# A change to a kernel

A Trainium2 kernel in raw Bass. Each change is traced through the code before it is run; then its result is given, and at the end why.

## The inputs

From the reference program:

~~~python
kernel_name = 'mk_perceiver_d1_seqx_r2_7d2ef6'
~~~

The reference program's inputs, by name, type and shape:

~~~text
x: float32 [8, 64, 512]
ctx_768: float32 [8, 1601, 384]
L0_xattn_Wq: float32 [512, 512]
L0_xattn_bq: float32 [512]
L0_xattn_Wk: float32 [512, 384]
L0_xattn_bk: float32 [512]
L0_xattn_Wv: float32 [512, 384]
L0_xattn_bv: float32 [512]
L0_xattn_Wo: float32 [512, 512]
L0_xattn_bo: float32 [512]
L0_attn_Wq: float32 [512, 512]
L0_attn_bq: float32 [512]
L0_attn_Wk: float32 [512, 512]
L0_attn_bk: float32 [512]
L0_attn_Wv: float32 [512, 512]
L0_attn_bv: float32 [512]
L0_attn_Wo: float32 [512, 512]
L0_attn_bo: float32 [512]
L0_ffn_Wg: float32 [8, 512]
L0_ffn_We: float32 [8, 512, 512]
L0_ffn_be: float32 [8, 512]
~~~

## The kernel

This version passes the check below. Parts that the changes do not touch are left out, as marked.

~~~python
from contextlib import ExitStack
import concourse.bass as bass
from concourse import mybir
ALU = mybir.AluOpType
ACT = mybir.ActivationFunctionType
AX = mybir.AxisListType
F32 = mybir.dt.float32
F16 = mybir.dt.float16
U32 = mybir.dt.uint32
P = 128
B, NQ, D = 8, 64, 512
NKV, DC = 1601, 384
H = 16
HD = D // H
E = 8
KD = D // P
KC = DC // P
NCH = 4
CH = -(-NKV // NCH)
NPAD = NCH * CH - NKV
TP = NCH * CH
NT = -(-NKV // P)
LAST = NKV - (NT - 1) * P
TT = B * NQ // P
NP = H // 2
RING = 4
# ... lines 27 to 33 stand in the diff
    with ExitStack() as ctx:
        def sb(name, shape, dt=F32):
            return ctx.enter_context(nc.sbuf_tensor(name, shape, dt))
        def sem(name):
            return ctx.enter_context(nc.semaphore(name))
        banks = ctx.enter_context(nc.psum_tensor("banks", [P, NCH + RING, 512], F32))
        scores, ring = banks[:, 0:NCH, :], banks[:, NCH:, :]
        ctx_raw = sb("ctx_raw", [P, KC * TP])
        raw = ctx_raw[:].rearrange("p (k t) -> p k t", k=KC)
        ctx_hi = sb("ctx_hi", [P, 2, KC, TP], F16)
        ctx_lo = sb("ctx_lo", [P, 2, KC, TP], F16)
        kw, vw = KD * TP // 2, NT * D // 2
        kv_mem = sb("kv_mem", [P, 2 * kw + 2 * vw])
        kx = kv_mem[:, 0:2 * kw].bitcast(F16).rearrange("p (g t) -> p g t", g=NP)
        vx = kv_mem[:, 2 * kw:2 * (kw + vw)].bitcast(F16).rearrange("p (t g h f) -> p t g h f", t=NT, g=NP, h=2)
        wkv_hi = sb("wkv_hi", [P, 2, KC, D], F16)
        wkv_lo = sb("wkv_lo", [P, 2, KC, D], F16)
        q_all = sb("q_all", [P, 2, KD, TT * P], F16)
        e_mem = sb("e_mem", [P, 2, KD, D], F16)
# ... lines 53 to 59 stand in the diff
        zt_hi = sb("zt_hi", [P, KD, TT * P], F16)
        zt_lo = sb("zt_lo", [P, KD, TT * P], F16)
        w_mem = sb("w_mem", [P, 2, KD, D], F16)
        wq_raw = kv_mem[:, 0:KD * D].rearrange("p (k n) -> p k n", k=KD)
        wk_raw = o_all[:].rearrange("p b n -> p (b n)")[:, 0:KC * D].rearrange("p (k n) -> p k n", k=KC)
        wv_raw = probs[:, 0:KC * D].rearrange("p (k n) -> p k n", k=KC)
        stages = [ctx_raw[:, i * KD * D:(i + 1) * KD * D].rearrange("p (k n) -> p k n", k=KD) for i in range(2)]
# ... lines 67 to 76 left out
        def late(words, since=0):
            at[0] = max(at[0], since) + words
            assert at[0] <= 2 * kw + 2 * vw
            return kv_mem[:, at[0] - words:at[0]]
# ... lines 81 to 83 left out
        va = [late(VA) for _ in range(2)]
        assert at[0] <= kw
        rows = late(TT * D, kw).rearrange("p (t n) -> p t n", t=TT)
        va += [late(VA) for _ in range(2)]
        v_aug = [v.rearrange("p (c f) -> p c f", c=KD) for v in va]
        bd = late(4 * KD * (P + 4), 2 * kw).rearrange("p (b c f) -> p b c f", b=4, c=KD)
        phi_q = late(KD * TT * P).rearrange("p (c t) -> p c t", c=KD)
        phi_k = o_all[:].rearrange("p b n -> p (b n)").rearrange("p (t n) -> p t n", t=TT)
        zden = probs[:, 0:TT * H].rearrange("p (t h) -> p t h", t=TT)
# ... lines 93 to 105 stand in the diff
        bvs = sb("bvs", [P, 2, 2])
        cst = sb("cst", [P, 2 * P + E])
        ident, blocks, rev = cst[:, 0:P], cst[:, P:2 * P], cst[:, 2 * P:]
        stats = sb("stats", [P, TT, 6])
        mv = sb("mv", [P, TT, 2])
        veps = sb("veps", [P, TT])
        half = sb("half", [P, 1])
        rstd = sb("rstd", [P, TT])
# ... lines 114 to 119 left out
        o_low = sb("o_low", [P, 2 * HD])
        raw_in = [sem(f"raw_in{k}") for k in range(KC)]
        x_in = [sem(f"x_in{t}") for t in range(TT)]
        small_in, wq_in, wk_in, wv_in = (sem(n) for n in ("small_in", "wq_in", "wk_in", "wv_in"))
        ctx_hi_ok, ctx_lo_ok = sem("ctx_hi_ok"), sem("ctx_lo_ok")
        w_hi_ok, w_lo_ok = sem("w_hi_ok"), sem("w_lo_ok")
        setup_ok = sem("setup_ok")
        ctx_lo_first = sem("ctx_lo_first")
        half_ok, bias_ok = sem("half_ok"), sem("bias_ok")
        ln_step = sem("ln_step")
        rstd_ok = sem("rstd_ok")
        xn_ok = sem("xn_ok")
# ... lines 132 to 142 stand in the diff
            hf = 1 if g < 4 else 0
            jobs = [("k", 2 * hf + r // 2, 2 * (r % 2)), ("k", 2 * hf + r // 2, 2 * (r % 2) + 1)]
# ... lines 145 to 151 stand in the diff
        wg_ok = sem("wg_ok")
        ot_full, ot_hi_ok, ot_ok = sem("ot_full"), sem("ot_hi_ok"), sem("ot_ok")
        xb_ok = sem("xb_ok")
        wo_full, x_ok = sem("wo_full"), sem("x_ok")
        zt_full, zt_hi_ok, zt_ok = sem("zt_full"), sem("zt_hi_ok"), sem("zt_ok")
        ones_ok = sem("ones_ok")
        k_full, v_full, q_full, v_out = sem("k_full"), sem("v_full"), sem("q_full"), sem("v_out")
        lin_ok, neg_ok, ex_ok, phi_ok = sem("lin_ok"), sem("neg_ok"), sem("ex_ok"), sem("phi_ok")
        kv_full, bd_ok, f_full, den_ok, z_ok, a_ok = (sem(n) for n in ("kv_full", "bd_ok", "f_full", "den_ok", "z_ok", "a_ok"))
        lg_full, gate_step, d_ok, e_ok, cw_ok, cwt_full, cwt_ok, be_full, be_ok = (
            sem(n) for n in ("lg_full", "gate_step", "d_ok", "e_ok", "cw_ok", "cwt_full", "cwt_ok", "be_full", "be_ok"))
        moe_full, acc_ok, out_ok = sem("moe_full"), sem("acc_ok"), sem("out_ok")
        SPLIT = 4
        ORDER = [(B - 2, g) for g in (4, 5, 6, 7)] + [(B - 1, g) for g in (0, 1, 2, 4)]
        WSTEPS = {at_step: divmod(i, 2) for i, at_step in enumerate(ORDER)}
        PLACES = (3, 4)
        FINAL = {3: [("ot", 0), ("ot", 1)] + fillers(3) + [("wo", 0)], 4: [("zt", 0), ("wo", 1), ("kk", 0)],
                 5: [("zt", 1), ("vv", 0), ("kk", 1)], 6: [("vv", 1), ("q2", 0)], 7: [("q2", 1)]}
        WITH_HI = ("k", "v", "ot", "zt")
        def jobs_of(g, final):
# ... lines 172 to 178 stand in the diff
            n_final += 1
        N0_LAST = (B - 1) * PER_B + PRE
        def after_final(job):
            return N0_LAST + final_at[job] + 1
        NW = len(w_slots)
        ODD = 4
        def norm_stats(dve, t, n):
            nc.vector.bn_stats(stats[:, t, :], xs[:, t, :]).then_inc(ln_step, 1)
            dve.wait_ge(ln_step, 3 * n + 1)
            nc.vector.bn_aggr(mv[:, t, :], stats[:, t, :]).then_inc(ln_step, 1)
            dve.wait_ge(ln_step, 3 * n + 2)
            nc.vector.tensor_scalar(veps[:, t:t + 1], mv[:, t, 1:2], EPS, None, ALU.add).then_inc(ln_step, 1)
        def norm_rows(dve, t, n):
            dve.wait_ge(rstd_ok, n + 1)
            nc.vector.tensor_scalar(xn[:, t, :], xs[:, t, :], mv[:, t, 0:1], rstd[:, t:t + 1],
                                    ALU.subtract, ALU.mult).then_inc(xn_ok, 1)
        def zt_low(t, bank):
            s = slice(t * P, (t + 1) * P)
            return nc.vector.tensor_tensor(zt_lo[:, :, s], bank.rearrange("p (k t) -> p k t", k=KD), zt_hi[:, :, s],
                                           ALU.subtract)
        def split_mm(dst, lhs, rhs, first=True, last=True):
            n = len(lhs) * 3
            i = 0
            for (lh, ll), (rh, rl) in zip(lhs, rhs):
                for a, b in P3:
                    mm = nc.tensor.matmul(dst, (lh, ll)[a], (rh, rl)[b],
# ... lines 205 to 223 stand in the diff
                    sp.dma_start(stages[(NW + p) % 2], we[bass.ds(j * 2 + (2 + p), 1)].rearrange("o p k n -> (o p) k n")).then_inc(st_in[(NW + p) % 2], 16)
            for t in range(TT):
                sp.wait_ge(acc_ok, E * TT + t + 1)
                sp.dma_start(out[t], xs[:, t, :]).then_inc(out_ok, 16)
            sp.wait_ge(out_ok, 16 * TT)
        def slot_of(i):
            return w_slots[i] if i < NW else e_slots[(i - NW) % 2]
        def weight_hi_part(act, w, hf):
            act.wait_ge(st_in[w % 2], 16 * (w // 2 + 1))
            k = slice(2 * hf, 2 * hf + 2)
            nc.scalar.mul(slot_of(w)[0][:, k, :], stages[w % 2][:, k, :], WS).then_inc(hi2_ok, 1)
        def weight_lo_part(dve, w, hf):
# ... lines 236 to 239 left out
            if hf:
                d.then_inc(lo2_ok, 1)
        def scale_stage(act, w):
            act.wait_ge(st_in[w % 2], 16 * (w // 2 + 1))
            nc.scalar.mul(stages[w % 2], stages[w % 2], WS).then_inc(scaled_ok, 1)
        def scaled_hi(act, w):
            act.wait_ge(scaled_ok, w - SPLIT + 1)
            nc.scalar.copy(slot_of(w)[0], stages[w % 2]).then_inc(hi2_ok, 1)
        def scaled_lo(pool, w):
            pool.wait_ge(lo2_ok, w)
            pool.wait_ge(hi2_ok, w + 1 + SPLIT)
            hi, lo = slot_of(w)
            nc.gpsimd.tensor_tensor(lo, stages[w % 2], hi, ALU.subtract).then_inc(lo2_ok, 1)
        def weight_lo(dve, i, n):
# ... lines 254 to 282 stand in the diff
            return mm
        def zt_by(w, t, bank):
            s = slice(t * P, (t + 1) * P)
            return split_mm(bank, [(zt_hi[:, k, s], zt_lo[:, k, s]) for k in range(KD)],
                            [(w[0][:, k, :], w[1][:, k, :]) for k in range(KD)])
        def ot_transposes(bg, hf, bank):
            for b in range(4):
                mm = nc.tensor.transpose(bank[:, b * P:(b + 1) * P], o_all[:, bg * 4 + b, hf * P:(hf + 1) * P], ident)
            return mm
# ... lines 292 to 297 left out
        def queries(tp, i, bank):
            s = slice(tp * 256, tp * 256 + 256)
            for c in (2 * i, 2 * i + 1):
                mm = split_mm(bank[:, (c % 2) * 256:(c % 2) * 256 + 256],
# ... lines 302 to 304 left out
        def final_job_tensor(pe, job, bank):
# ... lines 306 to 321 left out
            pe.wait_ge(ring_free, after_final(("zt", i)))
            return zt_by(w_slots[1 if kind == "kk" else 2], i, dst)
        def tail_tensor(pe):
            def kv(b):
# ... lines 326 to 331 left out
                for c in range(KD):
                    mm = nc.tensor.matmul(banks[:, ODD + 2 * (b % 2) + c // 2, (c % 2) * (P + 1):(c % 2 + 1) * (P + 1)],
                                          phi_k[r:r + 64, t, c * P:(c + 1) * P], v_aug[t][r:r + 64, c, :], start=True, stop=True)
                mm.then_inc(kv_full, 1)
            def numerators(t):
# ... lines 337 to 340 left out
                elif t == 2:
                    pe.wait_ge(v_out, 2)
                elif t == 3:
                    pe.wait_ge(a_ok, 2)
                for b in (2 * t, 2 * t + 1):
                    r = 64 * (b % 2)
                    for c in range(KD):
                        mm = nc.tensor.matmul(banks[r:r + 64, 2 * (t % 2) + c // 2, (c % 2) * (P + 4):(c % 2 + 1) * (P + 4)],
# ... lines 349 to 354 stand in the diff
                ot_transposes(1, i, banks[:, i, :]).then_inc(ot_full, 1)
            kv(1)
            for i in range(2):
                pe.wait_ge(ot_ok, i + 1)
                mm = ot_by_wo(2, banks[:, 2, :], i)
            mm.then_inc(wo_full, 1)
            ot_by_wo(3, banks[:, 3, :]).then_inc(wo_full, 1)
            kv(2)
            kv(3)
            for t in (2, 3):
                pe.wait_ge(xn_ok, TT + t + 1)
                rows_to_zt(t, banks[:, t, :]).then_inc(zt_full, 1)
            numerators(0)
            for t in (2, 3):
                pe.wait_ge(zt_ok, t - 1)
                zt_by(w_slots[1], t, banks[:, t, :]).then_inc(k_full, 1)
            pe.wait_ge(bd_ok, 4)
            for i in range(2):
                queries(1, i, banks[:, ODD + i, :]).then_inc(q_full, 1)
            pe.wait_ge(a_ok, 1)
            for t in (2, 3):
                zt_by(w_slots[2], t, banks[:, t - 2, :]).then_inc(v_full, 1)
# ... lines 377 to 391 left out
            for t in range(TT):
                if t < 2:
                    pe.wait_ge(a_ok, 3 + t)
                    rows_to_zt(2 + t, banks[:, ODD + 2 + t, :]).then_inc(zt_full, 1)
                pe.wait_ge(zt_ok, 2 + t + 1)
                zt_by(w_slots[4], t, banks[:, t, :]).then_inc(wo_full, 1)
                if t == 2:
                    normed(0)
            def first_expert(t):
                pe.wait_ge(zt_ok, 2 + TT + t + 1)
                zt_by(e_slots[0], t, banks[:, ODD + t, :]).then_inc(moe_full, 1)
            normed(1)
            pe.wait_ge(lo2_ok, NW + 1)
# ... lines 405 to 408 left out
            pe.wait_ge(wg_ok, 2)
            pe.wait_ge(x_ok, 2 + TT)
            for t in range(TT):
                pe.wait_ge(zt_ok, 2 + TT + t + 1)
                s = slice(t * P, (t + 1) * P)
                split_mm(banks[:, 0, t * E:(t + 1) * E], [(zt_hi[:, k, s], zt_lo[:, k, s]) for k in range(KD)],
                         [(wg_hl[:, 0, k, :], wg_hl[:, 1, k, :]) for k in range(KD)]).then_inc(lg_full, 1)
            first_expert(2)
            first_expert(3)
            pe.wait_ge(cw_ok, 1)
# ... lines 419 to 429 stand in the diff
            with pe.Fori(1, E // 2) as j:
                for p in range(2):
                    pe.wait_ge(lo2_ok, j * 2 + (NW + 1 + p))
                    for t in range(TT):
                        pe.wait_ge(acc_ok, j * 8 + (4 * p + t + 1))
                        zt_by(e_slots[p], t, banks[:, 4 * p + t, :]).then_inc(moe_full, 1)
# ... lines 436 to 446 left out
        def tail_scalar(act):
            for i in range(2):
                act.wait_ge(ot_full, i + 1)
                ot_high(1, i, banks[:, i, :]).then_inc(ot_hi_ok, 1)
# ... lines 451 to 453 left out
            for t in (2, 3):
                act.wait_ge(zt_full, n + 1)
                zt_high(t, banks[:, t, :]).then_inc(zt_hi_ok, 1)
# ... lines 457 to 461 left out
            for t in 2 * list(range(TT)):
                act.wait_ge(zt_full, n + 1)
                zt_high(t, banks[:, ODD + t, :]).then_inc(zt_hi_ok, 1)
                n += 1
# ... lines 466 to 472 stand in the diff
                    i = NW + 2 + p
                    act.wait_ge(st_in[i % 2], j * 16 + 16 * (i // 2 + 1))
                    nc.scalar.mul(slot_of(i)[0], stages[i % 2], WS).then_inc(hi2_ok, 1)
        def ot_low(bg, hf, bank):
# ... lines 477 to 497 left out
        def feature(dve, m, dst):
# ... lines 499 to 502 left out
            nc.vector.scalar_tensor_tensor(dst, a, 0.0, b, ALU.max, ALU.add).then_inc(phi_ok, 1)
        def final_job_vector(dve, job, bank):
            kind, i = job
            src = ring[:, bank, :]
# ... lines 507 to 513 stand in the diff
            elif kind == "kk":
                linear_rows(i, src, 1).then_inc(ring_free, 1)
                dve.wait_ge(ring_free, done)
                minimum(i)
            elif kind == "vv":
                values(i, src).then_inc(ring_free, 1)
            else:
                dve.wait_ge(phi_ok, i + 1)
                linear_columns(2 + i, i, src).then_inc(ring_free, 1)
                dve.wait_ge(ring_free, done)
                minimum(2 + i)
        def tail_vector(dve):
# ... lines 526 to 528 left out
            for i in range(2):
                dve.wait_ge(ot_hi_ok, i + 1)
                ot_low(1, i, banks[:, i, :]).then_inc(ot_ok, 1)
            for i in range(2):
                feature(dve, 2 + i, phi_q[:, 2 * i:2 * i + 2, 0:256])
            def norm_all(tiles, n0, c0, scale):
                for i, t in enumerate(tiles):
                    dve.wait_ge(wo_full, c0 + i + 1)
                    add_rows(t, banks[:, t, :], scale).then_inc(x_ok, 1)
# ... lines 538 to 586 left out
            def queries_in(i):
                dve.wait_ge(q_full, i + 1)
                dve.wait_ge(phi_ok, 5 + i)
                linear_columns(6 + i, i, banks[:, ODD + i, :]).then_inc(lin_ok, 1)
                dve.wait_ge(lin_ok, 3 + i)
                minimum(6 + i)
            def values_in(t):
                dve.wait_ge(v_full, t - 1)
                values(t, banks[:, t - 2, :]).then_inc(v_out, 1)
# ... lines 596 to 607 left out
            attention_rows(1)
            block_diagonal(6)
            block_diagonal(7)
            attention_rows(2)
# ... lines 612 to 618 stand in the diff
                dve.wait_ge(x_ok, 2 + t + 1)
            for t in range(TT - 1):
                added(t)
                if t == 2:
# ... lines 623 to 626 left out
                elif t == 1:
# ... lines 628 to 636 left out
            for t in range(TT):
                dve.wait_ge(moe_full, t + 1)
                nc.vector.scalar_tensor_tensor(xs[:, t, :], banks[:, ODD + t, :], lg[:, 14, t, 0:1], xs[:, t, :],
                                               ALU.mult, ALU.add).then_inc(acc_ok, 1)
            for t in range(TT):
                dve.wait_ge(be_full, t + 1)
                dve.wait_ge(acc_ok, t + 1)
                nc.vector.tensor_tensor(xs[:, t, :], banks[:, t, :], xs[:, t, :], ALU.add).then_inc(acc_ok, 1)
# ... lines 645 to 661 left out
        def gating(dve):
# ... lines 663 to 671 left out
            first, second, delta, ex, den, w1, w2 = (gate[:, i, :] for i in range(7))
# ... lines 673 to 699 left out
        def first_high(act, landed, src, parts):
            act.wait_ge(landed, 16)
            nc.scalar.mul(parts[0], src, WS).then_inc(w_hi_ok, 1)
        def first_low(dve, src, parts, n):
            dve.wait_ge(w_hi_ok, n + 1)
            nc.vector.scalar_tensor_tensor(parts[1], src, WS, parts[0], ALU.mult, ALU.subtract).then_inc(w_lo_ok, 1)
        @block.sync
        def _(sp):
            for t in range(TT):
                sp.dma_start(xs[:, t, :], x[:, t, :]).then_inc(x_in[t], 16)
            sp.dma_start(cst[:], consts).then_inc(small_in, 16)
            sp.dma_start(braw[:, 0, :], bq).then_inc(small_in, 16)
            sp.dma_start(braw[:, 1, :], bk).then_inc(small_in, 16)
            sp.dma_start(braw[:, 2, :], bq2).then_inc(small_in, 16)
            sp.dma_start(bvr[:], bvp).then_inc(small_in, 16)
            sp.dma_start(wq_raw, wq).then_inc(wq_in, 16)
            sp.dma_start(wk_raw, wk).then_inc(wk_in, 16)
            for k in range(KC):
                sp.dma_start(raw[:, k, :], ctxt[0, :, k, :]).then_inc(raw_in[k], 16)
            sp.dma_start(wv_raw, wv).then_inc(wv_in, 16)
            for k in range(KC):
                if k:
                    sp.wait_ge(ctx_lo_ok, k)
# ... lines 723 to 739 stand in the diff
            for t in range(TT):
                pool.wait_ge(ln_step, 3 * t + 3)
                if t == 0:
                    pool.wait_ge(half_ok, 1)
# ... lines 744 to 755 stand in the diff
                _, c, n = job
                t = slice(n * CH, (n + 1) * CH)
                return split_mm(ring[:, bank, 0:CH],
                                [(wkv_hi[:, 0, k, c * P:(c + 1) * P], wkv_lo[:, 0, k, c * P:(c + 1) * P]) for k in range(KC)],
                                [(ctx_hi[:, par, k, t], ctx_lo[:, par, k, t]) for k in range(KC)])
            _, hf, t0, nt = job
            f = slice(hf * 256, hf * 256 + 256)
            for i in range(nt):
                m = P if t0 + i < NT - 1 else LAST
                t = slice((t0 + i) * P, (t0 + i) * P + m)
                mm = split_mm(ring[0:m, bank, i * 256:(i + 1) * 256],
# ... lines 767 to 769 left out
        def pair_scores(g, par, n):
            for i, q in enumerate((qcur_hi, qcur_lo)):
                mm = nc.tensor.matmul(scores[:, n, 0:CH], q[:, par, g, :], kx[:, g, n * CH:(n + 1) * CH],
# ... lines 773 to 775 left out
        def _(pe):
            pe.wait_ge(small_in, 16 * 5)
            for t in range(TT):
                pe.wait_ge(xn_ok, t + 1)
                for k in range(KD):
                    mm = nc.tensor.transpose(ring[:, t, k * P:(k + 1) * P], xn[:, t, k * P:(k + 1) * P], ident)
                mm.then_inc(ring_full, 1)
            def q_products(c, parts, first, last):
                i, todo = 0, [(k, a, b) for a, b in parts for k in range(KD)]
                for k, a, b in todo:
                    mm = nc.tensor.matmul(scores[:, c, :], w_mem[:, a, k, c * P:(c + 1) * P], (zt_hi, zt_lo)[b][:, k, :],
# ... lines 787 to 796 left out
            for c in range(KD):
                q_products(c, P3[1:], False, True).then_inc(ring_full, 1)
                n += 1
            pe.wait_ge(ctx_lo_first, 1)
            pe.wait_ge(ctx_lo_ok, KC - 1)
            pe.wait_ge(w_lo_ok, 3)
            for g in range(4, 8):
                if g == 7:
                    pe.wait_ge(q_ok, 1)
                    pe.wait_ge(ring_free, n - 4)
                    for m in range(NCH):
                        mm = pair_scores(0, 0, m)
                    mm.then_inc(s_full, 1)
                for job in fillers(g):
                    if g == 4 and job[0] == "v":
                        pe.wait_ge(w_lo_ok, 4)
                    pe.wait_ge(ring_free, n - RING + 1)
                    project(job, 0, n % RING).then_inc(ring_full, 1)
                    n += 1
            def batch(i, par, final):
                n0 = i * PER_B + PRE
                n = 0
                for g in range(NP):
                    nxt_par, nxt_g = (par, g + 1) if g < NP - 1 else (1 - par, 0)
                    more = not (final and g == NP - 1)
# ... lines 822 to 840 stand in the diff
                        pe.wait_ge(ring_free, n0 + (n - RING + 1))
                        if job[0] in ("k", "v"):
                            mm = project(job, par if g < 4 else 1 - par, n % RING)
                        else:
# ... lines 845 to 856 stand in the diff
                    mm.then_inc(ring_full, 1)
                    n += 1
                return n
            with pe.Fori(0, TT - 1) as j:
                for par in (0, 1):
                    batch(j * 2 + par, par, False)
            batch(B - 2, 0, False)
            n = batch(B - 1, 1, True)
            tail_tensor(pe)
        def hi_job(job, bank):
# ... lines 867 to 870 left out
            if job[0] == "k":
                _, c, n = job
                for i in range(2):
                    r = slice(64 * i, 64 * i + 64)
                    a = nc.scalar.activation(kx[r, 2 * c + i, n * CH:(n + 1) * CH], ring[r, bank, 0:CH],
                                             ACT.Identity, bias=bqk[r, 1, c:c + 1])
                return a
            _, hf, t0, nt = job
# ... lines 879 to 885 stand in the diff
                                 accum_out=psums[:, par:par + 1]).then_inc(exp_ok, 1)
        @block.scalar
        def _(act):
            for t in range(TT):
                if t == TT - 1:
                    first_high(act, wq_in, wq_raw[:, 0:2], (w_mem[:, 0, 0:2], w_mem[:, 1, 0:2]))
                act.wait_ge(ring_full, t + 1)
                nc.scalar.copy(zt_hi[:, :, t * P:(t + 1) * P], ring[:, t, :].rearrange("p (k t) -> p k t", k=KD)).then_inc(hi_ok, 1)
# ... lines 894 to 896 left out
            for k in range(KC):
                act.wait_ge(raw_in[k], 16)
                nc.scalar.copy(ctx_hi[:, 0, k, :], raw[:, k, :]).then_inc(ctx_hi_ok, 1)
            act.wait_ge(bias_ok, 1)
            for c in range(KD):
                if c == 2:
                    first_high(act, wv_in, wv_raw, (wkv_hi[:, 1], wkv_lo[:, 1]))
                act.wait_ge(ring_full, n + 1)
                nc.scalar.activation(q_all[:, 0, c, :], scores[:, c, :], ACT.Identity,
                                     bias=bqk[:, 0, c:c + 1]).then_inc(hi_ok, 1)
# ... lines 907 to 913 stand in the diff
                    n += 1
            def batch(i, par, final, wb=None):
# ... lines 916 to 926 stand in the diff
                        if job[0] in WITH_HI:
                            act.wait_ge(ring_full, n0 + (n + 1))
                            hi_job(job, n % RING).then_inc(hi_ok, 1)
# ... lines 930 to 935 stand in the diff
                            elif g == 7:
                                scaled_hi(act, SPLIT)
                    for m in {4: [0], 5: [1], 6: [2], 7: [3]}.get(g, ()) if final else ():
                        feature_exp(act, m)
                    n += 1
            with act.Fori(0, TT - 1) as j:
                for par in (0, 1):
                    batch(j * 2 + par, par, False)
# ... lines 944 to 946 left out
        def lo_job(job, bank):
# ... lines 948 to 959 left out
            _, hf, t0, nt = job
# ... lines 961 to 976 left out
        def place_queries(par, b, parts=(0, 1)):
# ... lines 978 to 990 left out
        def _(dve):
# ... lines 992 to 999 left out
            nc.vector.tensor_scalar(bqk[:], braw[:, 0:2, :], WS, None, ALU.mult).then_inc(bias_ok, 1)
            for t in range(TT):
                if t == TT - 1:
                    first_low(dve, wq_raw[:, 0:2], (w_mem[:, 0, 0:2], w_mem[:, 1, 0:2]), 0)
                dve.wait_ge(hi_ok, t + 1)
                zt_low(t, ring[:, t, :]).then_inc(ring_free, 1)
# ... lines 1006 to 1008 left out
            nc.vector.tensor_tensor(ctx_lo[:, 0, 0, :], raw[:, 0, :], ctx_hi[:, 0, 0, :], ALU.subtract).then_inc(ctx_lo_first, 1)
# ... lines 1010 to 1012 left out
            for c in range(KD):
                if c == 2:
                    first_low(dve, wv_raw, (wkv_hi[:, 1], wkv_lo[:, 1]), 3)
                dve.wait_ge(hi_ok, n + 1)
                nc.vector.scalar_tensor_tensor(q_all[:, 1, c, :], scores[:, c, :], bqk[:, 0, c:c + 1],
                                               q_all[:, 0, c, :], ALU.add, ALU.subtract).then_inc(ring_free, 1)
# ... lines 1019 to 1024 stand in the diff
                for job in fillers(g):
                    dve.wait_ge(hi_ok, n + 1)
                    lo_job(job, n % RING).then_inc(ring_free, 1)
                    n += 1
            pair_norm(dve, 0, 1)
            def batch(i, par, final, wb=None):
                n0, h0 = i * PER_B + PRE, i * PER_B_HI + PRE
                n = h = 0
# ... lines 1033 to 1044 stand in the diff
                    if final and g == 4:
                        for t in range(2):
                            d = nc.vector.memset(v_aug[t][:, :, P:P + 1], 1.0)
                        d.then_inc(ones_ok, 1)
                    for m, job in enumerate(jobs_of(g, final)):
                        if job[0] in WITH_HI:
                            dve.wait_ge(hi_ok, h0 + (h + 1))
                            lo_job(job, n % RING).then_inc(ring_free, 1)
                            h += 1
                        else:
                            dve.wait_ge(ring_full, n0 + (n + 1))
# ... lines 1056 to 1063 left out
                        if m == 0 and g < KC and not final:
                            ctx_high(dve, g, 1 - par, i * 16 + 32)
                        if m == 0 and g in PLACES and not final:
                            p = PLACES.index(g)
                            d = place_queries(1 - par, i + 1, (p,))
                            if p == 1:
                                d.then_inc(q_ok, 1)
                        if m == 0 and (wb, g) in WSTEPS:
# ... lines 1072 to 1080 stand in the diff
                                            ALU.mult).then_inc(o_low_ok, 1)
                    dve.wait_ge(o_low_ok, i * NP + (g + 1))
                    for s in range(2):
                        r, f = slice(64 * s, 64 * s + 64), slice(HD * s, HD * s + HD)
# ... lines 1085 to 1091 stand in the diff
                    batch(j * 2 + par, par, False)
            batch(B - 2, 0, False, B - 2)
            batch(B - 1, 1, True, B - 1)
            tail_vector(dve)
_INS = ["x", "ctxt", "wq", "wk", "wv", "wop", "bq", "bk", "bvp", "bo",
        "wq2", "wk2", "wv2", "wo2", "bq2", "bk2", "bv2", "bo2", "wg", "we", "be", "consts"]
# ... lines 1098 to 1136 left out
~~~

## The check

Each version is built for the chip and then run in the instruction-level simulator with its race detector on. The run must end, and the outputs must be finite and agree with the reference within bounds. A version can fail by a data race, a semaphore race, a deadlock, NaN or inf, wrong values, a read of memory that it has not written, or a refusal by the build. The simulator fills memory that was never written with NaN and refuses most reads of bytes that still belong to an earlier tile. The race detector takes semaphore waits and drains, with what follows from them, as order. Queue order serves between TensorE's matmuls and transposes, except in the row-tile case below; on another engine it does not order a compute instruction's write after an earlier compute instruction's read, whatever the distance. It also counts as data races, when nothing orders them, two engines on one PSUM bank and 32-partition quadrant, reads included; two matmuls from different row tiles of one tiling mode into one bank and quadrant; and two Pool instructions in which different Q7 cores both read or both write the same 16 partitions, the cores being counted from each operand's start partition. A wait on an engine's compute instruction covers its earlier compute instructions. Most reads of SBUF or PSUM bytes last written under another tensor's name are refused, padding included.

## Change 1, to the kernel above

~~~diff
--- before.py
+++ after.py
@@ -27,7 +27,6 @@
 WS = 16.0
 SCALE = 1.0 / float(HD) ** 0.5
 EPS = 1e-5
-GROUPS = [(0, 4), (4, 4), (8, 4), (12, 1)]
 VJOBS = [(0, 2), (2, 2), (4, 2), (6, 1), (7, 2), (9, 1), (10, 2), (12, 1)]
 def perceiver_kernel(nc, x, ctxt, wq, wk, wv, wop, bq, bk, bvp, bo,
                      wq2, wk2, wv2, wo2, bq2, bk2, bv2, bo2, wg, we, be, consts, out):
@@ -53,7 +52,9 @@
         qcur_hi = sb("qcur_hi", [P, 2, NP, P], F16)
         qcur_lo = sb("qcur_lo", [P, 2, NP, P], F16)
         probs = sb("probs", [P, TP])
-        pt_hi = sb("pt_hi", [P, NT, P], F16)
+        p_hi = sb("p_hi", [P, NT * P], F16)
+        p_lo = sb("p_lo", [P, NT * P], F16)
+        pt_hi = sb("pt_hi", [P, 2, NT, P], F16)
         pt_lo = sb("pt_lo", [P, NT, P], F16)
         o_all = sb("o_all", [P, B, NP * HD])
         xs = sb("xs", [P, TT, D])
@@ -93,13 +94,14 @@
         zinv = probs[:, TT * H:2 * TT * H].rearrange("p (t h) -> p t h", t=TT)
         ot_hi, ot_lo = (q_all[:, i].rearrange("p (h s) t -> p h s t", h=2) for i in range(2))
         rowb = sb("rowb", [P, 4, D])
-        be_sb = sb("be_sb", [E, D])
-        wg_raw = sb("wg_raw", [P, KD, E])
-        wg_hl = sb("wg_hl", [P, 2, KD, E], F16)
-        lg = sb("lg", [P, 16, TT, E])
-        m8 = sb("m8", [P, TT, 8])
-        gate = sb("gate", [P, 8, TT])
-        cwt = sb("cwt", [E, TT, P])
+        be_sb = ctx_raw[0:E, 2 * KD * D:2 * KD * D + D]
+        behind = 2 * KD * D + D
+        wg_raw = ctx_raw[:, behind:behind + KD * E].rearrange("p (k e) -> p k e", k=KD)
+        wg_hl = ctx_raw[:, behind + KD * E:behind + 2 * KD * E].bitcast(F16).rearrange("p (h k e) -> p h k e", h=2, k=KD)
+        lg = late(16 * TT * E).rearrange("p (i t e) -> p i t e", i=16, t=TT)
+        m8 = late(TT * 8).rearrange("p (t e) -> p t e", t=TT)
+        gate = late(8 * TT).rearrange("p (i t) -> p i t", i=8)
+        cwt = late(TT * P)[0:E].rearrange("e (t p) -> e t p", t=TT)
         bqk = sb("bqk", [P, 2, KD])
         braw = sb("braw", [P, 3, KD])
         bvr = sb("bvr", [P, 2, 2])
@@ -132,11 +134,15 @@
         ring_full, hi_ok, ring_free = sem("ring_full"), sem("hi_ok"), sem("ring_free")
         s_full, s_max, mx_ok, exp_ok = sem("s_full"), sem("s_max"), sem("mx_ok"), sem("exp_ok")
         o_low_ok = sem("o_low_ok")
+        p_hi_ok, p_lo_ok = sem("p_hi_ok"), sem("p_lo_ok")
+        pt_hi_in, pt_lo_in = sem("pt_hi_in"), sem("pt_lo_in")
+        pads_ok = sem("pads_ok")
+        sp_passed = sem("sp_passed")
+        pt_free = sem("pt_free")
         rs_ok, rinv_ok, q_ok = sem("rs_ok"), sem("rinv_ok"), sem("q_ok")
         PRE = TT + KD + 2 * NCH + len(VJOBS)
-        PER_B = 8 * 9
-        PRE_HI = PRE
-        PER_B_HI = 8 * 8
+        PER_B = 8 * 5
+        PER_B_HI = 8 * 4
         assert PRE % RING == 0 and PER_B % RING == 0
         def fillers(g):
             r = g % 4
@@ -145,7 +151,7 @@
             return jobs + [("v", hf) + v for v in VJOBS[2 * r:2 * r + 2]]
         P3 = ((0, 0), (0, 1), (1, 0))
         st_in = [sem(f"st_in{i}") for i in range(2)]
-        row_in = sem("row_in")
+        row_in, be_in = sem("row_in"), sem("be_in")
         wg_in = sem("wg_in")
         scaled_ok = sem("scaled_ok")
         hi2_ok, lo2_ok = sem("hi2_ok"), sem("lo2_ok")
@@ -172,7 +178,6 @@
             return FINAL[g] if final and g in FINAL else fillers(g)
         final_at, n_final = {}, 0
         for step in range(8):
-            n_final += len(GROUPS)
             for job in jobs_of(step, True):
                 final_at[job] = n_final
                 n_final += 1
@@ -205,19 +210,35 @@
                                           start=first and i == 0, stop=last and i == n - 1)
                     i += 1
             return mm
-        def tail_sync(sp):
+        def load_rows(sp):
             for i, row in enumerate((bo, bk2, bv2, bo2)):
                 sp.dma_start(rowb[:, i, :], row.to_broadcast([P, D])).then_inc(row_in, 16)
-            sp.dma_start(be_sb[:], be).then_inc(row_in, 16)
-            sp.dma_start(wg_raw[:], wg).then_inc(wg_in, 16)
-            sp.wait_ge(ctx_lo_ok, B * KC - 1)
-            for i, w in enumerate((wop, wk2, wv2, wq2, wo2)):
-                if i >= 2:
-                    sp.wait_ge(lo2_ok, i - 1)
-                sp.dma_start(stages[i % 2], w).then_inc(st_in[i % 2], 16)
-            for i in range(NW, NW + 2):
-                sp.wait_ge(lo2_ok, i - 1)
-                sp.dma_start(stages[i % 2], we[i - NW]).then_inc(st_in[i % 2], 16)
+        def transpose_pair(sp, par, n):
+            sp.wait_ge(p_hi_ok, n)
+            sp.sem_inc(sp_passed, 1)
+            sp.wait_ge(pt_free, n)
+            sp.sem_inc(sp_passed, 1)
+            sp.dma_start(pt_hi[:, par], p_hi[:], transpose=True).then_inc(pt_hi_in, 16)
+            sp.wait_ge(p_lo_ok, n)
+            sp.sem_inc(sp_passed, 1)
+            sp.wait_ge(pt_free, n + 1)
+            sp.sem_inc(sp_passed, 1)
+            sp.dma_start(pt_lo[:], p_lo[:], transpose=True).then_inc(pt_lo_in, 16)
+        def stage_weight(sp, w):
+            if w == 0:
+                sp.wait_ge(ctx_lo_ok, B * KC - 2)
+            elif w == 1:
+                sp.wait_ge(ctx_lo_ok, B * KC - 1)
+            else:
+                sp.wait_ge(lo2_ok, w - 1)
+            src = (wop, wk2, wv2, wq2, wo2)[w] if w < NW else we[w - NW]
+            sp.dma_start(stages[w % 2], src).then_inc(st_in[w % 2], 16)
+            if w == 1:
+                sp.dma_start(be_sb, be).then_inc(be_in, 16)
+                sp.dma_start(wg_raw, wg).then_inc(wg_in, 16)
+        LOADS = {(B - 2, 3): (0, 1), (B - 2, 6): (2,), (B - 1, 0): (3,), (B - 1, 2): (4,), (B - 1, 5): (5,)}
+        def tail_sync(sp):
+            stage_weight(sp, NW + 1)
             with sp.Fori(0, (E - 2) // 2) as j:
                 for p in range(2):
                     sp.wait_ge(lo2_ok, j * 2 + (NW + 1 + p))
@@ -254,29 +275,26 @@
             dve.wait_ge(hi2_ok, n + SPLIT)
             hi, lo = slot_of(i)
             nc.vector.scalar_tensor_tensor(lo, stages[i % 2], WS, hi, ALU.mult, ALU.subtract).then_inc(lo2_ok, 1)
+        def add_bias(pool, row, t):
+            if row == 0:
+                pool.wait_ge(xn_ok, TT)
+                pool.wait_ge(row_in, 16 * 4)
+            nc.gpsimd.tensor_tensor(xs[:, t, :], xs[:, t, :], rowb[:, row, :], ALU.add).then_inc(xb_ok, 1)
+        def norm_rstd(pool, n):
+            pool.wait_ge(ln_step, 3 * n + 3)
+            t = n % TT
+            nc.gpsimd.tensor_tensor(rstd[:, t:t + 1], veps[:, t:t + 1], half[:], ALU.pow).then_inc(rstd_ok, 1)
         def tail_pool(pool):
-            def add_bias(row):
-                for t in range(TT):
-                    d = nc.gpsimd.tensor_tensor(xs[:, t, :], xs[:, t, :], rowb[:, row, :], ALU.add)
-                d.then_inc(xb_ok, 1)
-            def norm_rstd(n):
-                pool.wait_ge(ln_step, 3 * n + 3)
-                t = n % TT
-                nc.gpsimd.tensor_tensor(rstd[:, t:t + 1], veps[:, t:t + 1], half[:], ALU.pow).then_inc(rstd_ok, 1)
-            pool.wait_ge(xn_ok, TT)
-            pool.wait_ge(row_in, 16 * 5)
-            add_bias(0)
-            for n in (TT, TT + 1):
-                norm_rstd(n)
             scaled_lo(pool, SPLIT)
             for n in (TT + 2, TT + 3):
-                norm_rstd(n)
+                norm_rstd(pool, n)
             scaled_lo(pool, SPLIT + 1)
             pool.wait_ge(xn_ok, 2 * TT)
-            add_bias(3)
+            for t in range(TT):
+                add_bias(pool, 3, t)
             scaled_lo(pool, SPLIT + 2)
             for n in range(2 * TT, 3 * TT):
-                norm_rstd(n)
+                norm_rstd(pool, n)
         def rows_to_zt(t, bank):
             for k in range(KD):
                 mm = nc.tensor.transpose(bank[:, k * P:(k + 1) * P], rows[:, t, k * P:(k + 1) * P], ident)
@@ -349,6 +367,7 @@
                                               phi_q[:, c, b * NQ:(b + 1) * NQ], bd[:, b % 4, c, :], start=True, stop=True)
                 mm.then_inc(f_full, 1)
             assert n_final % RING == 0
+            pe.wait_ge(ring_free, N0_LAST + n_final - 2)
             kv(0)
             pe.wait_ge(ring_free, N0_LAST + n_final)
             for i in range(2):
@@ -419,11 +438,11 @@
             for t in range(TT):
                 mm = nc.tensor.transpose(banks[0:E, 1, t * P:(t + 1) * P], lg[:, 15, t, :], ident)
             mm.then_inc(cwt_full, 1)
-            pe.wait_ge(row_in, 16 * 5)
+            pe.wait_ge(be_in, 16)
             pe.wait_ge(lo2_ok, NW + 2)
             pe.wait_ge(cwt_ok, 1)
             for t in range(TT):
-                nc.tensor.matmul(banks[:, t, :], cwt[:, t, :], be_sb[:], start=True, stop=True).then_inc(be_full, 1)
+                nc.tensor.matmul(banks[:, t, :], cwt[:, t, :], be_sb, start=True, stop=True).then_inc(be_full, 1)
             for t in range(TT):
                 pe.wait_ge(acc_ok, TT + t + 1)
                 zt_by(e_slots[1], t, banks[:, ODD + t, :]).then_inc(moe_full, 1)
@@ -466,7 +485,7 @@
             act.wait_ge(d_ok, 1)
             nc.scalar.activation(gate[:, 3, :], gate[:, 2, :], ACT.Exp).then_inc(e_ok, 1)
             act.wait_ge(cwt_full, 1)
-            nc.scalar.copy(cwt[:], banks[0:E, 1, :].rearrange("e (t p) -> e t p", t=TT)).then_inc(cwt_ok, 1)
+            nc.scalar.copy(cwt, banks[0:E, 1, :].rearrange("e (t p) -> e t p", t=TT)).then_inc(cwt_ok, 1)
             with act.Fori(0, (E - 2) // 2) as j:
                 for p in range(2):
                     act.wait_ge(moe_full, j * 8 + (4 * p + 4))
@@ -507,7 +526,7 @@
             done = after_final(job)
             if kind == "wo":
                 if i == 0:
-                    dve.wait_ge(xb_ok, 1)
+                    dve.wait_ge(xb_ok, TT)
                 add_rows(i, src, 1.0 / WS ** 2).then_inc(ring_free, 1)
                 dve.wait_ge(ring_free, done)
                 norm_stats(dve, i, TT + i)
@@ -612,7 +631,7 @@
             zt_lows((0, 1), lambda t: ODD + t, 2)
             attention_rows(3)
             zt_lows((2,), lambda t: ODD + t, 4)
-            dve.wait_ge(xb_ok, 2)
+            dve.wait_ge(xb_ok, 2 * TT)
             def added(t):
                 dve.wait_ge(wo_full, 2 + t + 1)
                 add_rows(t, banks[:, t, :], 1.0 / WS).then_inc(x_ok, 1)
@@ -723,17 +742,39 @@
                 else:
                     sp.wait_ge(ctx_lo_first, 1)
                 sp.dma_start(raw[:, k, :], ctxt[1, :, k, :]).then_inc(raw_in[k], 16)
-            with sp.Fori(2, B) as b:
-                for k in range(KC):
-                    sp.wait_ge(ctx_lo_ok, b * KC - KC + k)
-                    sp.dma_start(raw[:, k, :], ctxt[bass.ds(b, 1), :, k, :].rearrange("o p t -> (o p) t")).then_inc(raw_in[k], 16)
+            transpose_pair(sp, 0, 1)
+            def batch(i, final=False, wb=None):
+                for g in range(NP):
+                    for w in LOADS.get((wb, g), ()):
+                        stage_weight(sp, w)
+                    if not (final and g == NP - 1):
+                        transpose_pair(sp, (g + 1) % 2, i * NP + (g + 2))
+                    if wb is None and 3 <= g < 3 + KC:
+                        k = g - 3
+                        sp.wait_ge(ctx_lo_ok, i * KC + (KC + k))
+                        sp.dma_start(raw[:, k, :], ctxt[bass.ds(i + 2, 1), :, k, :].rearrange("o p t -> (o p) t")).then_inc(raw_in[k], 16)
+            with sp.Fori(0, TT - 1) as j:
+                for par in (0, 1):
+                    batch(j * 2 + par)
+            load_rows(sp)
+            batch(B - 2, False, B - 2)
+            batch(B - 1, True, B - 1)
             tail_sync(sp)
         def split_lo(pool, k, par, n):
             pool.wait_ge(ctx_hi_ok, n)
             nc.gpsimd.tensor_tensor(ctx_lo[:, par, k, :], raw[:, k, :], ctx_hi[:, par, k, :],
                                     ALU.subtract).then_inc(ctx_lo_ok, 1)
+        def pair_low(pool, n, first=False):
+            pool.wait_ge(p_hi_ok, n)
+            if not first:
+                pool.wait_ge(pt_lo_in, n * 16 - 16)
+            else:
+                pool.wait_ge(pads_ok, 2)
+            nc.gpsimd.tensor_tensor(p_lo[:, 0:TP], probs[:], p_hi[:, 0:TP], ALU.subtract).then_inc(p_lo_ok, 1)
         @block.gpsimd
         def _(pool):
+            nc.gpsimd.memset(p_hi[:, TP:], 0).then_inc(pads_ok, 1)
+            nc.gpsimd.memset(p_lo[:, TP:], 0).then_inc(pads_ok, 1)
             nc.gpsimd.memset(half[:], -0.5).then_inc(half_ok, 1)
             nc.gpsimd.memset(qcur_hi[:].bitcast(U32), 0).then_inc(setup_ok, 1)
             nc.gpsimd.memset(qcur_lo[:].bitcast(U32), 0).then_inc(setup_ok, 1)
@@ -744,12 +785,24 @@
                 nc.gpsimd.tensor_tensor(rstd[:, t:t + 1], veps[:, t:t + 1], half[:], ALU.pow).then_inc(rstd_ok, 1)
             for k in range(1, KC):
                 split_lo(pool, k, 0, k + 1)
+            pair_low(pool, 1, True)
+            def batch(i, par, final=False, wb=None):
+                for g in range(NP):
+                    if final and g == 4:
+                        norm_rstd(pool, TT + 1)
+                    if not (final and g == NP - 1):
+                        pair_low(pool, i * NP + (g + 2))
+                    if g < KC and not final:
+                        split_lo(pool, g, 1 - par, i * KC + (KC + g + 1))
+                    if wb == B - 2 and 3 <= g < 3 + TT:
+                        add_bias(pool, 0, g - 3)
+                    if final and g == 3:
+                        norm_rstd(pool, TT)
             with pool.Fori(0, TT - 1) as j:
-                for par in (1, 0):
-                    for k in range(KC):
-                        split_lo(pool, k, par, j * (2 * KC) + (KC + (1 - par) * KC + k + 1))
-            for k in range(KC):
-                split_lo(pool, k, 1, (B - 1) * KC + k + 1)
+                for par in (0, 1):
+                    batch(j * 2 + par, par)
+            batch(B - 2, 0, False, B - 2)
+            batch(B - 1, 1, True, B - 1)
             tail_pool(pool)
         def project(job, par, bank):
             if job[0] == "k":
@@ -822,19 +875,10 @@
                     pe.wait_ge(exp_ok, i * NP + (g + 1))
                     if g == NP - 1 and more:
                         pe.wait_ge(q_ok, i + 2)
-                    for m, (t0, nt) in enumerate(GROUPS):
-                        pe.wait_ge(ring_free, n0 + (n - RING + 1))
-                        for t in range(t0, t0 + nt):
-                            w = P if t < NT - 1 else LAST
-                            mm = nc.tensor.transpose(ring[0:w, n % RING, (t - t0) * P:(t - t0 + 1) * P],
-                                                     probs[:, t * P:t * P + w], ident)
-                        mm.then_inc(ring_full, 1)
-                        n += 1
-                        if more:
+                    if more:
+                        for m in range(NCH):
                             mm = pair_scores(nxt_g, nxt_par, m)
-                    if more:
                         mm.then_inc(s_full, 1)
-                    t3 = n - 1
                     if g == 4 and not final:
                         pe.wait_ge(ctx_lo_ok, i * KC + 2 * KC - 1)
                     for job in jobs_of(g, final):
@@ -845,12 +889,13 @@
                             mm = final_job_tensor(pe, job, n % RING)
                         mm.then_inc(ring_full, 1)
                         n += 1
-                    pe.wait_ge(ring_free, n0 + (t3 + 1))
                     pe.wait_ge(ring_free, n0 + (n - RING + 1))
+                    pe.wait_ge(pt_hi_in, i * (16 * NP) + 16 * (g + 1))
+                    pe.wait_ge(pt_lo_in, i * (16 * NP) + 16 * (g + 1))
                     for t in range(NT):
                         w = P if t < NT - 1 else LAST
                         for a in (0, 1) if t == 0 else (1, 0):
-                            pt, h = (pt_hi, 2) if a == 0 else (pt_lo, 1)
+                            pt, h = (pt_hi[:, g % 2], 2) if a == 0 else (pt_lo, 1)
                             mm = nc.tensor.matmul(ring[:, n % RING, 0:h * 64], pt[0:w, t, :],
                                                   vx[0:w, t, g, 0:h, :].rearrange("p h f -> p (h f)"),
                                                   start=t == 0 and a == 0, stop=t == NT - 1 and a == 0)
@@ -879,7 +924,17 @@
             m = P if t0 + nt < NT else LAST
             return nc.scalar.copy(vx[0:m, t0:t0 + nt, 4 * hf:4 * hf + 4, 0, :],
                                   ring[0:m, bank, 0:nt * 256].rearrange("p (t g f) -> p t g f", t=nt, g=4))
-        def exponentials(act, par, n):
+        PHI_AT = 1
+        def pair_high(act, n, first=False):
+            act.wait_ge(exp_ok, n)
+            if first:
+                act.wait_ge(pads_ok, 2)
+            else:
+                act.wait_ge(pt_hi_in, n * 16 - 16)
+            nc.scalar.copy(p_hi[:, 0:TP], probs[:]).then_inc(p_hi_ok, 1)
+        def exponentials(act, par, n, first=False):
+            if not first:
+                act.wait_ge(p_lo_ok, n - 1)
             act.wait_ge(s_max, n)
             nc.scalar.activation(probs[:].rearrange("p (a b) -> p a b", a=NCH), scores[:, :, 0:CH], ACT.Exp,
                                  bias=nmx[:, par:par + 1], scale=SCALE / (WS * WS),
@@ -907,7 +962,8 @@
                 n += 1
             for g in range(4, 8):
                 if g == 7:
-                    exponentials(act, 0, 1)
+                    exponentials(act, 0, 1, True)
+                    pair_high(act, 1, True)
                 for job in fillers(g):
                     act.wait_ge(ring_full, n + 1)
                     hi_job(job, n % RING).then_inc(hi_ok, 1)
@@ -916,11 +972,6 @@
                 n0 = i * PER_B + PRE
                 n = 0
                 for g in range(NP):
-                    for t0, nt in GROUPS:
-                        act.wait_ge(ring_full, n0 + (n + 1))
-                        w = P if t0 + nt < NT else LAST
-                        nc.scalar.copy(pt_hi[0:w, t0:t0 + nt, :], ring[0:w, n % RING, 0:nt * P].rearrange("p (t q) -> p t q", t=nt)).then_inc(hi_ok, 1)
-                        n += 1
                     if (wb, g) in WSTEPS:
                         weight_hi_part(act, *WSTEPS[wb, g])
                     for m, job in enumerate(jobs_of(g, final)):
@@ -930,6 +981,8 @@
                         n += 1
                         if m == (2 if final and g == 3 else 0) and not (final and g == NP - 1):
                             exponentials(act, (g + 1) % 2, i * NP + (g + 2))
+                        if m == PHI_AT and not (final and g == NP - 1):
+                            pair_high(act, i * NP + (g + 2))
                         if final and m == 0 and g >= 4:
                             if g == 5:
                                 scale_stage(act, SPLIT)
@@ -1019,6 +1072,7 @@
                 n += 1
             dve.wait_ge(ring_free, n)
             place_queries(0, 0).then_inc(q_ok, 1)
+            nc.vector.memset(o_low[:], 0).then_inc(pt_free, 2)
             for g in range(4, 8):
                 if g == 7:
                     pair_max(dve, 0, 1)
@@ -1033,12 +1087,6 @@
                 for g in range(NP):
                     if final and g in (4, 5):
                         norm_rows(dve, g - 4, TT + g - 4)
-                    for t0, nt in GROUPS:
-                        dve.wait_ge(hi_ok, h0 + (h + 1))
-                        w = P if t0 + nt < NT else LAST
-                        nc.vector.tensor_tensor(pt_lo[0:w, t0:t0 + nt, :], ring[0:w, n % RING, 0:nt * P].rearrange("p (t q) -> p t q", t=nt),
-                                                pt_hi[0:w, t0:t0 + nt, :], ALU.subtract).then_inc(ring_free, 1)
-                        n, h = n + 1, h + 1
                     early = final and g in (4, 5)
                     if not (final and g == NP - 1) and not early:
                         pair_max(dve, (g + 1) % 2, i * NP + (g + 2))
@@ -1072,9 +1120,9 @@
                             weight_lo_part(dve, *WSTEPS[wb, g])
                     if final and g == 3:
                         dve.wait_ge(wg_in, 16)
-                        nc.vector.tensor_scalar(wg_hl[:, 0], wg_raw[:], WS, None, ALU.mult).then_inc(wg_ok, 1)
+                        nc.vector.tensor_scalar(wg_hl[:, 0], wg_raw, WS, None, ALU.mult).then_inc(wg_ok, 1)
                         dve.wait_ge(wg_ok, 1)
-                        nc.vector.scalar_tensor_tensor(wg_hl[:, 1], wg_raw[:], WS, wg_hl[:, 0], ALU.mult, ALU.subtract).then_inc(wg_ok, 1)
+                        nc.vector.scalar_tensor_tensor(wg_hl[:, 1], wg_raw, WS, wg_hl[:, 0], ALU.mult, ALU.subtract).then_inc(wg_ok, 1)
                     dve.wait_ge(ring_full, n0 + (n + 1))
                     dve.wait_ge(rinv_ok, i * NP + (g + 1))
                     nc.vector.tensor_scalar(o_low[:], ring[:, n % RING, 64:128], rinv[:, g % 2:g % 2 + 1], None,
@@ -1085,7 +1133,7 @@
                         v = nc.vector.scalar_tensor_tensor(o_all[r, bass.ds(i, 1), g * HD:(g + 1) * HD],
                                                            ring[r, n % RING, f].unsqueeze(1), rinv[r, g % 2:g % 2 + 1],
                                                            o_low[r, f].unsqueeze(1), ALU.mult, ALU.add)
-                    v.then_inc(ring_free, 1)
+                        v.then_inc((pt_free, ring_free)[s], 1)
                     n += 1
             with dve.Fori(0, TT - 1) as j:
                 for par in (0, 1):
~~~

### Trace

1. The hunks in diff order:
 - `GROUPS` is dropped.
 - `p_hi`, `p_lo` (F16) are added and `pt_hi` is doubled by parity.
 - `be_sb`, `wg_raw`, `wg_hl` move into `ctx_raw`; `lg`, `m8`, `gate`, `cwt` move into `kv_mem`.
 - New semaphores: `p_hi_ok`, `p_lo_ok`, `pt_hi_in`, `pt_lo_in`, `pads_ok`, `sp_passed`, `pt_free`, `be_in`. `PER_B` becomes 40 and `PER_B_HI` 32. `n_final` loses the groups.
 - Sync gets `load_rows`, `transpose_pair`, `stage_weight`, `LOADS` and a per-step `batch`.
 - Pool gets `add_bias` and `norm_rstd` as shared helpers, `pair_low`, and a per-step `batch`.
 - `xb_ok` counts per tile: waits become `TT` and `2 * TT`. Tail PE gets an extra `ring_free` wait and waits `be_in`.
 - PE loses the TensorE transposes and waits `pt_hi_in`, `pt_lo_in`.
 - ACT gets `PHI_AT`, `pair_high`, and a `p_lo_ok` wait in `exponentials`, and loses the `pt_hi` copies.
 - DVE loses the `pt_lo` subtractions, seeds `pt_free` by 2, and adds 1 per pair.

2. Space. Removed: 2048 (`be_sb`) + 128 + 128 + 2048 + 128 + 128 + 2048 = 6656 B. Added: 3 x 3328 = 9984 B. Net growth is 3328 B. The visible tensors sum to about 212,500 B against about 212,800 usable; lines 67-76 and 114-119 are left out, so no exact total can be formed.

3. Views. `ctx_raw` has 3*1604 = 4812 words; `stages` use 0..4096, `be_sb` 4096..4608, `wg_raw` to 4640, `wg_hl` to 4672: inside. `late`: `bd` ends at 6416+2112 = 8528, `phi_q` at 10576, `lg` 11088, `m8` 11120, `gate` 11152, `cwt` 11664, below 13072.

4. Does `be`/`wg` overwrite `raw[:, 2]` too early? `ctx_lo_ok` gets 2 from context 0 and 3 from each later one, 23 in all. `w == 0` waits 22 (k=0 and 1 of context 7 done; stage 0 covers words 0..2048). `w == 1` waits 23, and the two small loads follow it. Closed by `sp.wait_ge(ctx_lo_ok, B * KC - 1)`.

5. Ring counts. Each normal step has 4 jobs and one output, 5 x 8 = 40; hi jobs are 4 x 8 = 32. `PRE` = 4+4+8+8 = 24. The final batch has 4,4,4,7,3,3,2,1 jobs = 28, plus 8 outputs = 36, divisible by 4.

6. `kx` and `vx` without the removed waits. At step 3, `pair_scores(4)` follows step 2's output wait with n = 14: `ring_free >= n0 + 11`, so slots 0..10, all of steps 0 and 1, are finished; these wrote groups 4 and 5. For V at step 4, n = 24 gives `ring_free >= n0 + 21`, covering step 3's jobs 15..18. Ordered.

7. The `probs`, `p_hi`, `p_lo`, `pt` chain in steady state, pair n. `exponentials(n)` waits `p_lo_ok >= n-1`; Pool's `pair_low(n-1)` had waited `p_hi_ok >= n-1`, so ACT's and Pool's reads of `probs` and Pool's read of `p_hi` precede the rewrite. `pair_high(n)` also waits for the earlier transpose through `pt_hi_in >= 16(n-1)`; `pair_low(n)` likewise by `pt_lo_in`. `pt_hi` of pair n waits `pt_free >= n`, that is 2 + (n-2): same-parity pair n-2 consumed. `pt_lo` waits n+1: pair n-1 consumed. First trip n = 1: the seed of 2 meets both waits, and `pads_ok` 2 covers the padding. All transposes come from SP, so only one transposing stream exists, and the corruption that the Trainium skill's DMA page gives for two streams does not arise. How the builder maps the 3-D destination is not shown.

8. ACT's order in a middle trip, i = 2, g = 3: m = 0 runs `hi_job`, then `exponentials(act, 0, 21)`, raising `exp_ok` to 21; m = 1 runs `pair_high(act, 21)`, waiting `exp_ok >= 21`. Satisfied.

9. Does the same hold in the final batch, i = 7? The placing lines are `if m == (2 if final and g == 3 else 0)` for `exponentials` and `if m == PHI_AT` with `PHI_AT = 1` for `pair_high`. For g = 0..2 the order is 0 then 1. At g = 3 the jobs are ("ot",0), ("ot",1), four fillers, ("wo",0). Step g = 2 issued `exponentials` for pair 60, leaving `exp_ok` = 60. At g = 3, m = 1 issues `pair_high(act, 61)`, whose first line is `act.wait_ge(exp_ok, n)` with n = 61. `exponentials(act, 0, 61)` stands at m = 2, behind it on the same engine.

10. Can anything else raise `exp_ok` to 61? The only printed increment is the one closing `exponentials`, by `.then_inc(exp_ok, 1)` on `accum_out=psums`, one per pair; one call in the prologue plus one per step makes exactly 60 before this point. So ACT waits for its own later instruction. PE then blocks too: slot ("v",...) jobs need ACT's `hi_ok`, and step 4's `pe.wait_ge(exp_ok, ...)` needs 61. SP waits `p_hi_ok` 61 and Pool waits the same. No path frees ACT.

11. Other final steps: g = 4 and 5 have three jobs, g = 6 two, so m = 1 exists after m = 0; g = 7 is excluded in both. Weight loads: w=2 at (6,6) needs `lo2_ok` 1 from (6,5); w=3 at (7,0) needs 2 from (6,7); w=4 at (7,2) needs 3 from (7,1); w=5 at (7,5) needs 4 from (7,4). Sound. `norm_rstd(pool, TT)` after step 3 and `TT + 1` before step 4's `pair_low` wait only on DVE work of steps 3 and 4, which needs neither.

12. Weighing. The step-9 cycle lies on one in-order engine and is met on every schedule, at step 3 of the last batch. The space total and the transpose's layout rest on unseen lines and show no fault. Races checked in steps 4, 6 and 7 close. The forecast is a hang with ACT stopped on `exp_ok >= 61`.

Verdict before the run: it deadlocks (chance of passing: 3 in 100).

### Result

The version deadlocked.

~~~text
DeadlockException: Deadlock detected!
simulate(): machine quiescent with 13 timeline(s) still parked — deadlock:
  Core 0: ACT waits for an instruction of its own.
  The program has branches, so an instruction said to be still to come may never run.
  Core 0: ACT is stuck at I-5644 (EventSemaphore, just before kernel.py:934): exp_ok (Sem128) is 60 and must be >= 61. ACT I-5651 (Activation, kernel.py:939) would add 1, but comes 5 instructions after this wait, on the same engine; 3 more instructions would add to it.
  Core 0: PE is stuck at I-3903 (EventSemaphore, just before kernel.py:209): ring_free (Sem124) is 321 and must be >= 322. DVE I-7154 (TensorScalarPtr, kernel.py:1010) would add 1, but comes 1 instruction after I-7153, where
~~~

## Trying a fix

Step 9 found it: in the message, `exp_ok` stays at 60 against 61 because `pair_high` at `m == PHI_AT` precedes `exponentials` at `m == 2`, as "an instruction of its own" says. The repair moves `pair_high` behind it in that step only.

~~~diff
--- before.py
+++ after.py
@@ -982,5 +982,5 @@
                         if m == (2 if final and g == 3 else 0) and not (final and g == NP - 1):
                             exponentials(act, (g + 1) % 2, i * NP + (g + 2))
-                        if m == PHI_AT and not (final and g == NP - 1):
+                        if m == (PHI_AT + 2 if final and g == 3 else PHI_AT) and not (final and g == NP - 1):
                             pair_high(act, i * NP + (g + 2))
                         if final and m == 0 and g >= 4:
~~~

At final step 3, `exponentials` for pair 61 now runs at m = 2 and `pair_high` at m = 3, among seven jobs, so no wait precedes its own increment. Every count and all space stay as they were. Pair 60's transpose needs only outputs of earlier steps, so no new cycle appears. The risk is a fault in the unseen tail or early `pair_max` lines that the hang hid: the moved gate tiles or final weight loads. Chance of passing: 82 in 100.

The patched version passed the check.

The patched version passed, so the deadlock is gone and no later fault in the check shows; it was not run on a chip. The pass bears out the forecast: none of the risks it named came true. The patch cures the order itself and adds no wait. It gives up only the earlier place of `pair_high` in final step 3, now two jobs later. Every other step that runs both already places it at m = 1, after `exponentials` at m = 0, so no other place needs mending.

## Why change 1 failed

The rule comes from the code and the message: an engine that runs its queue in order cannot wait for an increment made by a later instruction of its own. Before the change `exponentials` stood late in this step too, but no printed ACT wait on `exp_ok` stood ahead of it. A chip would hang too (not run): the Trainium skill's PSUM page calls ScalarE's queue strict FIFO.

The trace in hindsight. The verdict before the run was right. Steps 9 and 10 decided it.

Step 10 is wrong on where PE stops. With n0 = 304 the two ("v", ...) fillers wait for `ring_free` of 320 and 321, which the reached 321 meets; the 322 in the message is the wait before ("wo", 0), at n = 21. That wait needs the slot of the first ("k", ...) filler, which DVE frees only after ACT's `hi_ok`, so PE still blocks behind ACT.

Step 11, "which needs neither", is false: step 4's DVE work opens with `norm_rows(dve, g - 4, TT + g - 4)`, which at g = 4 waits for `rstd_ok` from `norm_rstd(pool, TT)`. The order is still free of a cycle, since that call needs only step 3's statistics.

Of the doubts left in step 12, the space was settled when change 1 was built and reached the simulator; the patched version's pass settles the transpose's layout, for the simulator only.

To carry over. When a new wait needs an increment that only the same engine makes, check in every step, the special-cased ones too, here `final and g == 3`, that the increment is issued before the wait.
